# A change to a kernel

A Trainium2 kernel in raw Bass. Each change is traced through the code before it is run; then its result is given, and at the end why.

## The inputs

The reference program's inputs, by name, type and shape:

~~~text
x: float32 [6250, 256]
src: int32 [100000]
dst: int32 [100000]
edge_weight: float32 [100000]
L0_gnn_W0: float32 [256, 256]
L0_gnn_b0: float32 [256]
L0_gnn_g0: float32 [256]
L0_gnn_beta0: float32 [256]
L0_gnn_W1: float32 [256, 256]
L0_gnn_b1: float32 [256]
L0_gnn_g1: float32 [256]
L0_gnn_beta1: float32 [256]
L0_ffn_Wr: float32 [256, 8]
L0_ffn_br: float32 [8]
L0_ffn_ln_g: float32 [8, 256]
L0_ffn_ln_b: float32 [8, 256]
L0_ffn_W1: float32 [8, 256, 1024]
L0_ffn_b1: float32 [8, 1024]
L0_ffn_W2: float32 [8, 1024, 256]
L0_ffn_b2: float32 [8, 256]
L1_gnn_W_self: float32 [256, 256]
L1_gnn_b_self: float32 [256]
L1_gnn_W_msg: float32 [256, 256]
L1_gnn_b_msg: float32 [256]
L1_gnn_ln_gamma: float32 [256]
L1_gnn_ln_beta: float32 [256]
L1_ffn_attention_mask: float32 [8, 1, 1, 512]
L1_ffn_wr: float32 [256, 1]
L1_ffn_br: float32 [1]
L1_ffn_w1: float32 [256, 1024]
L1_ffn_b1: float32 [1024]
L1_ffn_w2: float32 [1024, 256]
L1_ffn_b2: float32 [256]
~~~

## The kernel

This version passes the check below. Parts that the changes do not touch are left out, as marked.

~~~python
from contextlib import ExitStack
import numpy as np
import concourse.bass as bass
from concourse import mybir
ALU = mybir.AluOpType
ACT = mybir.ActivationFunctionType
AX = mybir.AxisListType.X
F32 = mybir.dt.float32
BF16 = mybir.dt.bfloat16
F16 = mybir.dt.float16
U16 = mybir.dt.uint16
I32 = mybir.dt.int32
P = 128
N = 6250
D = 256
KB = D // P
H = 1024
HB = H // P
NT = -(-N // P)
LAST = N - (NT - 1) * P
E = 100000
EC = 784
EROWS = E // EC
ETAIL = E - EROWS * EC
# ... lines 25 to 30 stand in the diff
SGROUPS = 7
SSTEP = SGROUPS * SE
PARTS = ((0, 98), (98, 441), (441, EC))
SENT = PARTS[-1][0]
KEYBITS = 13
NONE = P
LOWBITS = 9
LOW = 1 << LOWBITS
EX = 8
TOP = 2
FT = 256
MOE_TILES = (TOP * N + EX * (FT - 1)) // FT
KEEP = N // 2 - 1
MOD_TILES = -(-KEEP // FT)
EPS = 1e-5
ROUNDS, WAYS = 4, 15
U = 7
STEPS = NT // U
PLACED = (EC - SENT) // NT
assert PLACED * NT == EC - SENT and SENT % SSTEP == 0
assert STEPS * U == NT and EC % SSTEP == 0 and MOE_TILES % 2 == 0
class Chain:
    def __init__(self, eng, sem):
        self.eng, self.sem, self.n, self.base = eng, sem, 0, 0
    def done(self, ins):
        ins.then_inc(self.sem, 1)
        self.n += 1
    def settle(self, but=0):
        self.eng.wait_ge(self.sem, self.base + self.n - but)
    def link(self, ins):
        self.done(ins)
        self.settle()
    def enter(self, i, per):
        self.start, self.per, self.base = self.n, per, i * per
    def leave(self, iterations):
        assert self.n - self.start == self.per, (self.n - self.start, self.per)
        self.n, self.base = self.start + iterations * self.per, 0
def gate(eng, sem, value, passed):
    eng.wait_ge(sem, value)
    eng.sem_inc(passed, 1)
class PoolWait:
    def __init__(self, p, pool, sem):
        self.p, self.pool, self.sem = p, pool, sem
        p.nc.gpsimd.memset(p.idle[:], 0.0).then_inc(sem, 1)
        pool.wait_ge(sem, 1)
    def __call__(self, sem, value, before):
        self.pool.wait_ge(self.sem, before + 1)
        self.pool.wait_ge(sem, value)
        self.p.nc.gpsimd.tensor_tensor(self.p.idle[:, 0:1], self.p.idle[:, 1:2], self.p.idle[:, 1:2],
                                       ALU.add).then_inc(self.sem, 1)
def rows(dram, t, n=P):
    return dram[t * P:t * P + n, :]
def tiles(dram, a, b):
    return dram[a * P:b * P, :].rearrange("(t p) d -> p t d", p=P)
class Program:
    def __init__(self, nc, ctx):
        self.nc, self.ctx, self.names, self.stage = nc, ctx, 0, ""
    def sb(self, name, shape, dt=F32, ctx=None):
        return (ctx or self.ctx).enter_context(self.nc.sbuf_tensor(self.stage + name, shape, dt))
    def ps(self, name, shape, ctx):
        return ctx.enter_context(self.nc.psum_tensor(self.stage + name, shape, F32))
    def sem(self, name, ctx):
        return self.nc.alloc_semaphore(self.stage + name)
def sort_edges_and_normalize(p, io, dram):
    nc = p.nc
    with ExitStack() as ctx:
        key = [p.sb(f"key{k}", [P, EC], I32, ctx) for k in range(2)]
        weight = p.weight1
        win_i = p.sb("win_i", [P, EC], I32, ctx)
        win = p.sb("win", [P, EC], BF16, ctx)
        mask = p.sb("mask", [P, 3, EC], BF16, ctx)
        ones_row = p.sb("ones_row", [P, EC], BF16, ctx)
        pos = p.sb("pos", [P, EC], F32, ctx)
        pos_i = p.sb("pos_i", [P, EC], I32, ctx)
        lane = p.sb("lane", [P, EC], I32, ctx)
        local = p.sb("local_sh", [P, EC], I32, ctx)
        addr = [p.sb("addr0", [P, EC], I32, ctx), p.addr1]
        rec = [p.sb("rec0", [P, EC], I32, ctx), p.rec1]
        count = p.sb("count", [P, NT], F32, ctx)
        room = p.acc[:].rearrange("p t d -> p (t d)")
# ... lines 111 to 115 left out
        spare = p.sb("spare", [P, PLACED], F32, ctx)
# ... lines 117 to 119 left out
        hot = room[:, used:used + PLACED * (NCH + 3 * P) // 2].bitcast(F16).rearrange("p (b c) -> p b c", b=PLACED)
        edge_col, edge_lane = (p.edge_weight[:, k * (EC - SENT):(k + 1) * (EC - SENT)] for k in range(2))
        edge_high, edge_low = (p.edge_row[:, k * (EC - SENT):(k + 1) * (EC - SENT)].bitcast(F32) for k in range(2))
        numbers = p.edge_local[:, 0:NCH // 2].bitcast(F16)
        placed = [p.ps(f"placed{k}", [P, 2, 512], ctx) for k in range(2)]
        b = Binning(p, ctx, NT, NCH)
        psw = [p.ps("psw", [P, 512], ctx), b.psrow[:, 512:1024]]
# ... lines 127 to 138 left out
        def _(pool):
# ... lines 140 to 145 left out
            c.done(nc.gpsimd.iota(p.chunk_no[:], [[1, NCH]], base=0, channel_multiplier=0,
# ... lines 147 to 161 left out
        def _(act):
# ... lines 163 to 169 left out
            with act.Fori(0, STEPS) as i:
                for u in range(U):
                    for j in range(PLACED):
                        n = PLACED * (U * i + u) + j
                        act.wait_ge(s_lane, n + 1)
                        for part, value in enumerate((edge_high, edge_low)):
                            nc.scalar.activation(hot[:, j, NCH + part * P:NCH + (part + 1) * P],
                                                 hot[:, j, NCH + 2 * P:NCH + 3 * P], ACT.Copy,
                                                 scale=value[:, bass.ds(n, 1)]).then_inc(s_scaled, 1)
            act.wait_ge(s_placed, PLACED + EC - SENT + 2)
            nc.scalar.activation(p.edge_local[:, 0:NCH].rearrange("p (b c) -> p b c", b=2),
                                 placed[0][:, :, 0:NCH // 2], ACT.Copy, scale=float(LOW)).then_inc(s_whole, 1)
# ... lines 182 to 220 left out
        def _(pe):
            def place(slot, start=False, stop=False):
                for part in range(2):
                    for half in range(2):
                        mm = nc.tensor.matmul(placed[part][:, half, 0:NCH // 2],
                                              hot[:, slot, NCH + part * P:NCH + (part + 1) * P],
                                              hot[:, slot, half * (NCH // 2):(half + 1) * (NCH // 2)],
                                              start=start, stop=stop)
                return mm
# ... lines 230 to 245 left out
            with pe.Fori(0, STEPS) as i:
# ... lines 247 to 254 left out
        def _(dve):
            c = Chain(dve, s_dve)
            def spread(n, slot):
                dve.wait_ge(s_placed, n + 2)
                at = bass.ds(n, 1)
                nc.vector.tensor_scalar(hot[:, slot, NCH + 2 * P:NCH + 3 * P], numbers[:, 0:P], edge_lane[:, at], None,
                                        ALU.is_equal).then_inc(s_lane, 1)
                nc.vector.tensor_scalar(hot[:, slot, 0:NCH], numbers, edge_col[:, at], None,
# ... lines 263 to 276 left out
            c.done(nc.vector.memset(p.edge_local[:, NCH:], 0.0))
            nc.vector.memset(hot, 0.0).then_inc(s_hot, 1)
            dve.wait_ge(s_hot, 1)
            for k in range(PLACED):
                nc.vector.memset(spare[:, k:k + 1], 0.0).then_inc(s_placed, 1)
            for k in range(2):
# ... lines 283 to 290 left out
                with dve.Fori(0, STEPS) as i:
                    c.enter(i, U)
                    for u in range(U):
# ... lines 294 to 296 left out
                        elif u == 0:
# ... lines 298 to 304 left out
                if k == 1:
                    b.table(dve, c, k, p.tile_of[k])
                    dve.wait_ge(s_placed, PLACED + 1)
                for first, end in PARTS if k == 0 else ((0, EC),):
                    part = slice(first, end)
                    with dve.Fori(0, STEPS) as i:
# ... lines 311 to 354 left out
                if k == 0:
                    b.table(dve, c, k, p.tile_of[k])
# ... lines 357 to 359 left out
            with dve.Fori(0, STEPS) as i:
# ... lines 361 to 367 left out
            whole = p.edge_local[:, 0:NCH].rearrange("p (b c) -> p b c", b=2)
            nc.vector.tensor_tensor(whole, whole, placed[1][:, :, 0:NCH // 2], ALU.add).then_inc(s_whole, 1)
class RowNorm:
    def __init__(self, p, ctx):
# ... lines 372 to 376 left out
        self.half = p.sb(tag + "half", [P, NT], F32, ctx)
# ... lines 378 to 385 left out
    def finish(self, dve, c):
        v, st = self.p.nc.vector, self.stats
        c.done(v.tensor_tensor(self.mean[:], st[:, :, 1], st[:, :, 4], ALU.add))
        c.done(v.tensor_tensor(self.half[:], st[:, :, 1], st[:, :, 4], ALU.subtract))
# ... lines 390 to 392 left out
        c.done(v.tensor_tensor(self.half[:], self.half[:], self.half[:], ALU.mult))
        c.done(v.tensor_scalar(self.var[:], self.var[:], 4.0 / D, None, ALU.mult))
        c.settle()
        c.link(v.tensor_tensor(self.var[:], self.var[:], self.half[:], ALU.add))
# ... lines 397 to 400 left out
    def apply(self, dve, buf, out):
# ... lines 402 to 404 left out
        with dve.Fori(0, STEPS) as i:
# ... lines 406 to 409 left out
    def apply_rest(self, act, buf, out):
        act.wait_ge(self.s_shift, 1)
        with act.Fori(0, STEPS) as i:
# ... lines 413 to 423 left out
def send_steps(sp, made, dram, buf, sem):
    with sp.Fori(0, STEPS) as i:
# ... lines 426 to 429 left out
class Binning:
    def __init__(self, p, ctx, bins, chunks):
# ... lines 432 to 435 left out
        self.start = p.sb(tag + "start", [P, bins], F32, ctx)
        self.total = p.sb(tag + "total", [P, 2 * bins + 2], F32, ctx)
        self.total_i = p.sb(tag + "total_i", [P, bins + 1], I32, ctx)
        self.full = p.sb(tag + "full", [P, bins + 1], F32, ctx)
        self.cum = p.sb(tag + "cum", [P, bins], F32, ctx)
        self.onesb = p.sb(tag + "onesb", [P, bins], F32, ctx)
        self.ended = p.sb(tag + "ended", [P, chunks], F32, ctx)
        self.ps = p.ps(tag + "ps", [P, 512], ctx)
        self.psrow = p.ps(tag + "psrow", [P, 1024], ctx)
        self.s_count = p.sem(tag + "s_count", ctx)
        self.s_sums = p.sem(tag + "s_sums", ctx)
        self.s_whole = p.sem(tag + "s_whole", ctx)
        self.s_cum = p.sem(tag + "s_cum", ctx)
        self.s_ended = p.sem(tag + "s_ended", ctx)
        self.s_row = p.sem(tag + "s_row", ctx)
    def products(self, pe, k, count, s_count):
        p, nc, B = self.p, self.p.nc, self.bins
        pe.wait_ge(s_count, k + 1)
        nc.tensor.matmul(self.ps[:, 0:B], p.before[:], self.count[:], start=True, stop=True)
        nc.tensor.matmul(self.ps[:, 64:64 + B], p.ones[:], self.count[:], start=True, stop=True)
        nc.tensor.matmul(self.ps[0:B, 128:129], self.count[:], p.ones[:, 0:1], start=True, stop=True).then_inc(self.s_sums, 1)
        pe.wait_ge(self.s_whole, k + 1)
        nc.tensor.matmul(self.ps[0:B, 192:193], p.upto[0:B, 0:B], self.full[0:B, B:B + 1],
                         start=True, stop=True).then_inc(self.s_cum, 1)
        pe.wait_ge(self.s_ended, k + 1)
        for a in range(0, self.chunks, 512):
            n = min(512, self.chunks - a)
            last = nc.tensor.matmul(self.psrow[0:1, a:a + n], p.ones[0:B, 0:1], self.ended[0:B, a:a + n],
                                    start=True, stop=True)
        last.then_inc(self.s_row, 1)
    def starts(self, dve, c, k, shift, chunk):
        p, nc, B = self.p, self.p.nc, self.bins
        c.done(nc.vector.memset(self.onesb[:], 1.0))
        c.done(nc.vector.memset(self.total[:], 0.0))
        c.settle()
        dve.wait_ge(self.s_sums, k + 1)
        c.done(nc.vector.tensor_copy(self.start[:], self.ps[:, 0:B]))
        c.done(nc.vector.tensor_scalar(self.total[:, 0:B], self.ps[:, 64:64 + B], float(chunk - 1), None, ALU.add))
        c.done(nc.vector.tensor_scalar(self.total[0:B, B:B + 1], self.ps[0:B, 128:129], float(chunk - 1), None, ALU.add))
        c.settle()
        c.link(nc.vector.tensor_copy(self.total_i[:], self.total[:, 0:B + 1]))
        c.link(nc.vector.tensor_single_scalar(self.total_i[:], self.total_i[:], shift, ALU.arith_shift_right))
        c.link(nc.vector.tensor_copy(self.full[:], self.total_i[:]))
        nc.vector.tensor_tensor_scan(self.cum[:], self.onesb[:], self.full[:, 0:B], 0.0,
                                     ALU.mult, ALU.add).then_inc(self.s_whole, 1)
        dve.wait_ge(self.s_whole, k + 1)
        c.link(nc.vector.tensor_tensor(self.cum[:], self.cum[:], self.full[:, 0:B], ALU.subtract))
        c.link(nc.vector.tensor_scalar(self.cum[:], self.cum[:], float(chunk), -1.0, ALU.mult, ALU.add))
        c.link(nc.vector.tensor_tensor(self.start[:], self.start[:], self.cum[:], ALU.add))
    def table(self, dve, c, k, row):
        p, nc, B, M = self.p, self.p.nc, self.bins, self.chunks
        dve.wait_ge(self.s_cum, k + 1)
        c.link(nc.vector.tensor_copy(self.total[0:B, B + 1:B + 2], self.ps[0:B, 192:193]))
        nc.vector.tensor_scalar(self.ended[0:B, :], p.chunk_no[0:B, 0:M], self.total[0:B, B + 1:B + 2], None,
                                ALU.is_ge).then_inc(self.s_ended, 1)
        dve.wait_ge(self.s_row, k + 1)
        c.link(nc.vector.tensor_scalar(row[0:1, 0:M], self.psrow[0:1, 0:M], float(B - 1), None, ALU.min))
def unpack_table(p, table, fields):
    nc = p.nc
    with ExitStack() as ctx:
        raw = p.sb(f"raw{fields}", [P, QW, fields], I32, ctx)
        loc_i = p.sb(f"loc_i{fields}", [P, QW], I32, ctx)
        s_raw, s_dve = p.sem("s_raw", ctx), p.sem("s_dve", ctx)
        block = ctx.enter_context(nc.Block())
        @block.sync
        def _(sp):
            sp.dma_start(raw[:], table.rearrange("(p q) a -> p q a", p=P)).then_inc(s_raw, 16)
        @block.vector
        def _(dve):
            c = Chain(dve, s_dve)
            dve.wait_ge(s_raw, 16)
            if fields == 1:
                c.link(nc.vector.tensor_tensor(p.edge_local[:], p.edge_local[:], raw[:, :, 0], ALU.add))
                c.link(nc.vector.tensor_copy(raw[:, :, 0], p.edge_local[:]))
            c.done(nc.vector.tensor_single_scalar(p.edge_row[:], raw[:, :, 0], (1 << KEYBITS) - 1, ALU.bitwise_and))
            c.done(nc.vector.tensor_single_scalar(loc_i[:], raw[:, :, 0], KEYBITS, ALU.arith_shift_right))
            if fields == 2:
                c.done(nc.vector.tensor_copy(p.edge_weight[:], raw[:, :, 1].bitcast(F32)))
            c.settle()
            c.link(nc.vector.tensor_copy(p.edge_local[:], loc_i[:]))
# ... lines 516 to 542 stand in the diff
                with eng.Fori(0, STEPE) as i:
                    step(i, 0)
            else:
                with eng.Fori(0, NT // 2) as i:
                    step(i, 2)
                for i in range(NT // 2, STEPE):
                    step(i, NT % 2 if i == NT // 2 else 0)
        @block.scalar
        def _(act):
            def fill(h, c0):
                nc.scalar.activation(row_slot[:, h * EU:(h + 1) * EU], p.edge_row[:, bass.ds(c0, EU)],
                                     ACT.Copy).then_inc(s_rows[h], 1)
            for h in range(GROUPS):
                fill(h, h * EU)
            def step(i, owns):
                for h in range(GROUPS):
                    q = h // 2
# ... lines 560 to 566 stand in the diff
                            act.wait_ge(s_flip, 2 * i + q + 1)
                            nc.scalar.activation(own_flip[:, q, :], ps_flip[q][:, 0:D], ACT.Copy).then_inc(s_copied, 1)
                        else:
                            gate(act, s_own, 2 * i + q + 1, s_taken)
                            nc.scalar.activation(flat(p.xb[:, bass.ds(2 * i + q, 1), :]), ps_own[q][:, 0:D],
                                                 ACT.Copy).then_inc(s_kept, 1)
            over_steps(act, step)
            if own is not None:
# ... lines 575 to 581 stand in the diff
                    for u in range(h * EU, (h + 1) * EU):
                        pool.indirect_dma_start(
                            got[:, u, 0:D], None, source,
                            bass.IndirectOffsetOnAxis(ap=row_slot[:, u:u + 1], axis=0)).then_inc(s_got[h], 16)
# ... lines 586 to 611 stand in the diff
                                                 own_rhs[kb], start=(kb == 0), stop=False)
                            nc.tensor.matmul(ps_own[q][:, 0:D], p.ones[0:1, :], own_bias[:], start=False,
                                             stop=True).then_inc(s_own, 1)
# ... lines 615 to 623 stand in the diff
                if weighted:
                    ins.then_inc(s_built, 1)
                    dve.wait_ge(s_built, built)
# ... lines 627 to 651 stand in the diff
        self.p, self.rhs, self.cols, self.put, self.take, self.then = p, rhs, cols, put, take, then
        n = len(rhs)
        self.slots = p.sb("pr_rows", [P, U, n, D], F32, ctx)
        self.flip = p.sb("pr_flip", [P, U, n * D], F32, ctx)
        self.spare = p.sb("pr_spare", [P, 6], F32, ctx)
        self.ps_flip = [p.ps(f"pr_psflip{i}", [P, 512], ctx) for i in range(4)]
        self.ps_out = [p.ps(f"pr_psout{i}", [P, 512], ctx) for i in range(4)]
        self.s_put, self.s_flip, self.s_copied, self.s_out, self.s_taken = (
            p.sem(f"pr_{x}", ctx) for x in ("s_put", "s_flip", "s_copied", "s_out", "s_taken"))
    def steps(self, eng, tile):
        with eng.Fori(0, STEPS - 1) as i:
            self.i = i
            for u in range(U):
                tile(U * i + u, u, U)
        self.i = STEPS - 1
        for u in range(U):
            tile(U * (STEPS - 1) + u, u, U - 1 - u)
    PUT, FLIP = 4, 2
    def dve(self, dve, c):
        p, n = self.p, len(self.rhs)
        follows = self.then is not None
        def put(t, u):
            for ins in self.put(t, [self.slots[:, u, k, :] for k in range(n)]):
                ins.then_inc(self.s_put, 1)
        for k in range(3):
            p.nc.vector.memset(self.spare[:, k:k + 1], 0.0).then_inc(self.s_taken, 1)
        for t in range(self.PUT):
            put(t, t)
        def tile(t, u, more):
            if u == 0 and follows:
                if isinstance(self.i, int):
                    c.leave(STEPS - 1)
                else:
                    c.enter(self.i, U)
            dve.wait_ge(self.s_out, t + 1)
            self.take(t, self.ps_out[BANK[u]]).then_inc(self.s_taken, 1)
            if more >= self.PUT:
                put(t + self.PUT, (u + self.PUT) % U)
            if follows:
                dve.wait_ge(self.s_taken, t + 4)
                c.done(self.then(t))
        self.steps(dve, tile)
        c.settle()
        dve.wait_ge(self.s_taken, NT + 3)
    def pe(self, pe):
        nc, n = self.p.nc, len(self.rhs)
        def flip(t, u):
            pe.wait_ge(self.s_put, n * t + n)
            pe.wait_ge(self.s_copied, t + 1)
            for k in range(n):
                for kb in range(KB):
                    last = nc.tensor.transpose(self.ps_flip[BANK[u]][:, (k * KB + kb) * P:(k * KB + kb + 1) * P],
                                               self.slots[:, u, k, kb * P:(kb + 1) * P], self.p.ident[:])
            last.then_inc(self.s_flip, 1)
        for t in range(self.FLIP):
            flip(t, t)
        def tile(t, u, more):
            if more >= self.FLIP:
                flip(t + self.FLIP, (u + self.FLIP) % U)
            pe.wait_ge(self.s_copied, t + 4)
            pe.wait_ge(self.s_taken, t + 1)
            for k in range(n):
                for kb in range(KB):
                    last = nc.tensor.matmul(self.ps_out[BANK[u]][:, 0:self.cols],
                                            self.flip[:, u, (k * KB + kb) * P:(k * KB + kb + 1) * P],
                                            self.rhs[k][kb], start=(k + kb == 0), stop=(k == n - 1 and kb == KB - 1))
            last.then_inc(self.s_out, 1)
        self.steps(pe, tile)
    def act(self, act):
        nc, n = self.p.nc, len(self.rhs)
        for k in range(3):
            nc.scalar.activation(self.spare[:, 3 + k:4 + k], self.p.eps[:], ACT.Copy).then_inc(self.s_copied, 1)
        def tile(t, u, more):
            act.wait_ge(self.s_flip, t + 1)
            nc.scalar.activation(self.flip[:, u, :], self.ps_flip[BANK[u]][:, 0:n * D], ACT.Copy).then_inc(self.s_copied, 1)
        self.steps(act, tile)
class Scatter:
    def __init__(self, p, ctx, table, addr, fields):
        self.p, self.table, self.source, self.fields = p, table, addr, fields
        self.addr = p.sb("sc_addr", [P, SSTEP], I32, ctx)
# ... lines 732 to 735 left out
    def run(self, pool, parts):
# ... lines 737 to 752 left out
        for n, (first, end, gate) in enumerate(parts):
            if gate is not None:
# ... lines 755 to 761 left out
            with pool.Fori(first - start - 1, end - start - 1) as k:
# ... lines 763 to 770 left out
def second_scatter(p, ctx):
    return Scatter(p, ctx, p.table1, p.addr1, [p.rec1, p.weight1])
def gnn_dense(p, wk, mean_of_edges, row_bias, gamma, beta, func, residual, copy, scatters):
    nc, v = p.nc, p.nc.vector
    with ExitStack() as ctx:
        deg = p.sb("g_deg", [P, NT], F32, ctx)
        norm, norm2 = RowNorm(p, ctx), RowNorm(p, ctx)
        def put(t, slots):
            a, x = flat(p.acc[:, bass.ds(t, 1), 0:D]), flat(p.xb[:, bass.ds(t, 1), :])
# ... lines 780 to 783 left out
        def take(t, psum):
            plus = row_bias[:] if mean_of_edges else flat(p.xb[:, bass.ds(t, 1), :])
            return v.tensor_tensor(flat(p.acc[:, bass.ds(t, 1), 0:D]), psum[:, 0:D], plus, ALU.add)
        def then(t):
            return norm.take(flat(p.acc[:, bass.ds(t, 1), 0:D]), t)
# ... lines 789 to 795 left out
        if scatters is not None:
# ... lines 797 to 799 left out
        def _(dve):
            c = Chain(dve, s_dve)
            if mean_of_edges:
                c.link(v.tensor_scalar(deg[:], p.acc[:, :, D], 1.0, None, ALU.max))
# ... lines 804 to 806 left out
            def center(t, u):
                v.scalar_tensor_tensor(out=centered[:, u, :], in0=flat(p.acc[:, bass.ds(t, 1), 0:D]),
# ... lines 809 to 817 left out
            def tile(t, u, more):
                x = flat(p.acc[:, bass.ds(t, 1), 0:D])
# ... lines 820 to 822 left out
                if residual is not None:
# ... lines 824 to 827 left out
                if residual is not None:
# ... lines 829 to 836 left out
            if residual is not None:
                c.settle()
                norm2.finish(dve, c)
                norm2.apply(dve, p.acc, p.xb)
# ... lines 841 to 844 left out
        def _(act):
            pr.act(act)
            norm.root(act)
            with act.Fori(0, STEPS) as i:
                for u in range(U):
                    act.wait_ge(s_scaled, U * i + u + 1)
                    out = flat(p.xb[:, bass.ds(U * i + u, 1), :]) if residual is None else active[:, u, :]
                    nc.scalar.activation(out, scaled[:, u, :], func).then_inc(s_active, 1)
            if residual is not None:
                norm2.root(act)
                norm2.apply_rest(act, p.acc, p.xb)
        if scatters is not None:
# ... lines 857 to 859 left out
        if residual is None:
# ... lines 861 to 864 left out
        else:
            @block.sync
            def _(sp):
# ... lines 868 to 870 left out
                with sp.Fori(0, STEPS - 2) as i:
# ... lines 872 to 970 left out
def dispatch(p, into, places, choices, normed):
    nc, v = p.nc, p.nc.vector
    with ExitStack() as ctx:
# ... lines 974 to 981 left out
        def _(dve):
# ... lines 983 to 993 left out
            with dve.Fori(0, STEPS - 1) as i:
# ... lines 995 to 998 left out
        def _(pool):
            ready = PoolWait(p, pool, s_idle)
            with pool.Fori(0, STEPS) as i:
# ... lines 1002 to 1009 left out
def combine(p, source, choices, add_xb, share, norm, sent, normed, last):
    nc, v = p.nc, p.nc.vector
    with ExitStack() as ctx:
        got = p.sb("c_got", [P, U, TOP, D], F32, ctx)
# ... lines 1014 to 1016 left out
        per_tile = choices + int(add_xb) + int(norm is not None)
        s_slot = [s(f"s_slot{u}") for u in range(U)]
        s_got = [s(f"s_got{u}") for u in range(U)]
        block = ctx.enter_context(nc.Block())
        @block.vector
        def _(dve):
# ... lines 1023 to 1028 left out
            with dve.Fori(0, STEPS) as i:
                c.enter(i, U * per_tile)
                for u in range(U):
                    t = U * i + u
                    x = flat(p.acc[:, bass.ds(t, 1), 0:D])
                    if add_xb:
                        c.link(v.tensor_tensor(x, x, flat(p.xb[:, bass.ds(t, 1), :]), ALU.add))
                    dve.wait_ge(s_got[u], 16 * choices * i + 16 * choices)
                    for k in range(choices - 1):
                        c.link(v.scalar_tensor_tensor(out=x, in0=got[:, u, k, :], scalar=share[:, k, bass.ds(t, 1)],
                                                      in1=x, op0=ALU.mult, op1=ALU.add))
                    k = choices - 1
                    c.done(v.scalar_tensor_tensor(out=x, in0=got[:, u, k, :], scalar=share[:, k, bass.ds(t, 1)],
# ... lines 1042 to 1044 left out
                    if norm is not None:
                        c.done(norm.take(x, t))
            c.leave(STEPS)
            if norm is not None:
                c.settle()
                norm.finish(dve, c)
                norm.apply(dve, p.acc, p.xb)
        @block.sync
        def _(sp):
            done_per = U * per_tile
            with sp.Fori(0, STEPS - 1) as i:
                sp.wait_ge(s_dve, done_per * i + done_per)
                sp.dma_start(sent[bass.ds(P * U * i, P * U), :].rearrange("(t p) d -> p t d", p=P),
                             p.acc[:, bass.ds(U * i, U), 0:D]).then_inc(s_sent, 16)
            sp.wait_ge(s_dve, done_per * STEPS)
            first = U * (STEPS - 1)
            sp.dma_start(tiles(sent, first, NT - 1), p.acc[:, first:NT - 1, 0:D]).then_inc(s_sent, 16)
            sp.dma_start(rows(sent, NT - 1, last), p.acc[0:last, NT - 1, 0:D]).then_inc(s_sent, 16)
            sends = STEPS + 1
            if norm is not None:
# ... lines 1065 to 1068 left out
        def _(pool):
            ready = PoolWait(p, pool, s_idle)
            with pool.Fori(0, STEPS) as i:
                for u in range(U):
                    ready(s_slot[u], choices * i + choices, U * i + u)
                    for k in range(choices):
                        pool.indirect_dma_start(got[:, u, k, :], None, source,
                                                bass.IndirectOffsetOnAxis(ap=slot[:, u, k:k + 1], axis=0)).then_inc(s_got[u], 16)
        if norm is not None:
            @block.scalar
            def _(act):
                norm.root(act)
                norm.apply_rest(act, p.acc, p.xb)
def ffn(p, source, result, count, weights, experts, func, scatters):
    nc, v = p.nc, p.nc.vector
    W1, W2, b1, b2 = weights
    with ExitStack() as ctx:
# ... lines 1086 to 1097 left out
        ps_x = p.ps("f_ps_x", [P, KB, FT], ctx)
        ps_h = [p.ps(f"f_ps_h{i}", [P, 512], ctx) for i in range(4)]
        ps_y = [p.ps(f"f_ps_y{i}", [P, 512], ctx) for i in range(2)]
# ... lines 1101 to 1105 left out
        if scatters is not None:
# ... lines 1107 to 1110 left out
        def over_tiles(eng, tile):
            for t in range(2):
                tile(t, t, 0, t == 0, False)
            with eng.Fori(0, pairs) as i:
# ... lines 1115 to 1118 left out
        def expert(eng, t):
            return eng.value_load(p.expert_of[0:1, bass.ds(t, 1)], min_val=0, max_val=EX - 1)
        @block.sync
        def _(sp):
# ... lines 1123 to 1144 left out
            with sp.Fori(0, ahead) as i:
# ... lines 1146 to 1152 left out
        def _(pe):
# ... lines 1154 to 1161 left out
            def tile(t, k, uses, first, last):
# ... lines 1163 to 1165 left out
                for j in range(HB):
                    if not (first and j < 4):
                        pe.wait_ge(s_act, HB * t + j - 3)
                    for kb in range(KB):
                        mm = nc.tensor.matmul(ps_h[j % 4][:, 0:FT], w1[:, wk, kb, j * P:(j + 1) * P], xT[:, kb, :],
                                              start=(kb == 0), stop=(kb == KB - 1))
                    mm.then_inc(s_up, 1)
# ... lines 1173 to 1176 left out
                for j in range(HB):
                    pe.wait_ge(s_act, HB * t + j + 1)
                    for blk in range(2):
                        mm = nc.tensor.matmul(ps_y[blk][:, 0:D], hT[:, k, j, blk * P:(blk + 1) * P], w2[:, wk, j, :],
                                              start=(j == 0), stop=(j == HB - 1))
                mm.then_inc(s_down, 1)
# ... lines 1183 to 1219 left out
        if scatters is not None:
# ... lines 1221 to 1223 left out
def choose_larger_half(p):
    nc, v = p.nc, p.nc.vector
    with ExitStack() as outer:
# ... lines 1227 to 1244 left out
        with ExitStack() as ctx:
# ... lines 1246 to 1253 left out
            ps_n = p.ps("h_ps_n", [P, 512], ctx)
            s_dve, s_n, s_sum = (p.sem("h2_" + n, ctx) for n in ("s_dve", "s_n", "s_sum"))
# ... lines 1256 to 1258 left out
            def _(pe):
                for r in range(2):
                    for n in range(ROUNDS):
                        pe.wait_ge(s_n, (ROUNDS + 1) * r + n + 1)
                        nc.tensor.matmul(ps_n[:, 0:WAYS], p.ones[:], nums[:], start=True, stop=True).then_inc(s_sum, 1)
                    pe.wait_ge(s_n, (ROUNDS + 1) * (r + 1))
                    nc.tensor.matmul(ps_n[:, 0:1], p.ones[:], num, start=True, stop=True).then_inc(s_sum, 1)
                pe.wait_ge(s_n, 2 * ROUNDS + 3)
                nc.tensor.matmul(ps_n[:, 64:64 + NT], p.before[:], tie[:], start=True, stop=True)
                nc.tensor.matmul(ps_n[:, 128:128 + NT], p.ones[:], tie[:], start=True, stop=True).then_inc(s_sum, 1)
                pe.wait_ge(s_n, 2 * ROUNDS + 4)
                nc.tensor.matmul(ps_n[:, 0:1], p.before[:], num, start=True, stop=True).then_inc(s_sum, 1)
            @block.vector
            def _(dve):
# ... lines 1273 to 1288 left out
                def search(r, values, first):
                    c.link(v.memset(at, first))
                    for n in range(ROUNDS):
# ... lines 1292 to 1296 left out
                        dve.wait_ge(s_sum, (ROUNDS + 1) * r + n + 1)
# ... lines 1298 to 1302 left out
                    dve.wait_ge(s_sum, (ROUNDS + 1) * (r + 1))
# ... lines 1304 to 1316 left out
                dve.wait_ge(s_sum, 2 * ROUNDS + 3)
# ... lines 1318 to 1325 left out
                dve.wait_ge(s_sum, 2 * ROUNDS + 4)
# ... lines 1327 to 1341 left out
def build(nc, io, out):
# ... lines 1343 to 1347 left out
    with ExitStack() as ctx:
        p = Program(nc, ctx)
        p.ident, p.before, p.upto, p.ones, p.iota = (p.sb(n, [P, P]) for n in ("ident", "before", "upto", "ones", "iota"))
        p.chunk_no, p.part_no, p.node_no = p.sb("chunk_no", [P, NCH]), p.sb("part_no", [P, 1]), p.sb("node_no", [P, NT])
        p.eps, p.idle = p.sb("eps", [P, 1]), p.sb("idle", [1, 2])
        p.acc, p.xb = p.sb("acc", [P, NT, D + 1]), p.sb("xb", [P, NT, D])
        p.edge_row, p.edge_local, p.edge_weight = p.sb("edge_row", [P, QW], I32), p.sb("edge_local", [P, QW]), p.sb("edge_weight", [P, QW])
        p.addr1, p.rec1, p.weight1 = p.sb("addr1", [P, EC], I32), p.sb("rec1", [P, EC], I32), p.sb("weight1", [P, EC])
# ... lines 1356 to 1363 left out
        p.tile_of = [p.sb(f"tile_of{k}", [1, NCH], I32) for k in range(2)]
# ... lines 1365 to 1400 left out
        stage("half", choose_larger_half)
# ... lines 1402 to 1405 left out
def kernel(**inputs):
# ... lines 1407 to 1410 left out
    for name in INS:
        a = np.ascontiguousarray(inputs[name])
        arrays[f"in_{name}"] = a
        io[name] = nc.dram_tensor(f"in_{name}", a.shape, mybir.dt.from_np(a.dtype), kind="ExternalInput").ap()
    out = nc.dram_tensor("out", (N, D), F32, kind="ExternalOutput").ap()
    build(nc, io, out)
    r = run_bass_kernel_spmd(nc, [arrays], core_ids=[0])
    return r.results[0]["out"]
~~~

## The check

Each version is built for the chip and then run in the instruction-level simulator with its race detector on. The run must end, and the outputs must be finite and agree with the reference within bounds. A version can fail by a data race, a semaphore race, a deadlock, NaN or inf, wrong values, a read of memory that it has not written, or a refusal by the build. The simulator fills memory that was never written with NaN and refuses most reads of bytes that still belong to an earlier tile.

## Change 1, to the kernel above

~~~diff
--- before.py
+++ after.py
@@ -25,6 +25,7 @@
 EU = 8
 GROUPS = 4
 SU = GROUPS * EU
+HALF, QUARTERS = 4, 4
 NCH = -(-((E + NT * (P - 1)) // P) // SU) * SU
 QW = NCH + SU
 SE = 7
@@ -516,27 +517,35 @@
 def sum_over_edges(p, source, order, weighted, own=None):
     nc = p.nc
     with ExitStack() as ctx:
+        cols = D if weighted else D + 1
         row_slot = p.sb("row_slot", [P, SU], I32, ctx)
-        got = p.sb("got", [P, SU, D + 1], F32, ctx)
-        onehot = p.sb("onehot", [P, EU, P], F32, ctx)
-        spare = p.sb("spare", [P, 3], F32, ctx)
-        sums = [p.ps(f"sums{i}", [P, 512], ctx) for i in range(4)]
+        got = p.sb("got", [P, SU, cols], F32, ctx)
+        onehot = p.sb("onehot", [P, QUARTERS * HALF, P], F32, ctx)
+        spare = p.sb("spare", [P, 4], F32, ctx)
+        if weighted:
+            banks = [p.ps(f"sums{i}", [P, 512], ctx) for i in range(4)]
+            sums = [[banks[2 * half + j // 2][:, j % 2 * D:(j % 2 + 1) * D] for j in range(HALF)]
+                    for half in range(2)]
+        else:
+            banks = [p.ps(f"sums{i}", [P, 512], ctx) for i in range(8)]
+            sums = [[banks[half * HALF + j][:, 0:cols] for j in range(HALF)] for half in range(2)]
         s = lambda name: p.sem(name, ctx)
         s_rows = [s(f"s_rows{h}") for h in range(GROUPS)]
         s_got = [s(f"s_got{h}") for h in range(GROUPS)]
-        s_filled = s("s_filled")
-        s_ready, s_built, s_onehot, s_sum, s_added = s("s_ready"), s("s_built"), s("s_onehot"), s("s_sum"), s("s_added")
+        s_added = [s(f"s_added{j}") for j in range(HALF)]
+        s_filled, s_ready, s_built, s_onehot, s_sum = (
+            s("s_filled"), s("s_ready"), s("s_built"), s("s_onehot"), s("s_sum"))
         if own is not None:
             own_rhs, own_biases = own
             own_row, own_flip = p.sb("own_row", [P, 2, D], F32, ctx), p.sb("own_flip", [P, 2, D], F32, ctx)
-            own_bias = p.sb("own_bias", [1, D], F32, ctx)
+            own_bias = p.weight1[0:1, 0:D]
             ps_flip = [p.ps(f"own_ps_flip{q}", [P, 512], ctx) for q in range(2)]
             ps_own = [p.ps(f"own_ps{q}", [P, 512], ctx) for q in range(2)]
             s_put, s_flip, s_copied, s_own, s_taken, s_kept = (
                 s("own_" + x) for x in ("s_put", "s_flip", "s_copied", "s_own", "s_taken", "s_kept"))
         block = ctx.enter_context(nc.Block())
         STEPE = NCH // SU
-        HALF = EU // 2
+        PER = SU // HALF
         assert STEPE > NT // 2
         def over_steps(eng, step):
             if own is None:
@@ -560,7 +569,7 @@
                     if h % 2 == 0 and q < owns:
                         nc.scalar.activation(own_row[:, q, :], flat(p.xb[:, bass.ds(2 * i + q, 1), :]),
                                              ACT.Copy).then_inc(s_put, 1)
-                    act.wait_ge(s_sum, SU * i + (h + 1) * EU)
+                    act.wait_ge(s_sum, PER * i + 2 * h + 2)
                     fill(h, SU * i + SU + h * EU)
                     if q < owns:
                         if h % 2 == 0:
@@ -575,7 +584,8 @@
                 act.wait_ge(s_kept, NT)
         @block.gpsimd
         def _(pool):
-            pool.wait_ge(s_ready, 1)
+            if not weighted:
+                pool.wait_ge(s_ready, 1)
             with pool.Fori(0, STEPE) as i:
                 for h in range(GROUPS):
                     gate(pool, s_rows[h], i + 1, s_filled)
@@ -586,26 +596,27 @@
         @block.tensor
         def _(pe):
             pe.wait_ge(s_ready, 1)
-            if own is not None:
-                pe.wait_ge(s_ready, 2)
             def step(i, owns):
-                for h in range(GROUPS):
-                    pe.wait_ge(s_got[h], 16 * EU * i + 16 * EU)
-                    for u in range(EU):
-                        n = h * EU + u
-                        if u % HALF == 0:
-                            pe.wait_ge(s_onehot, 2 * GROUPS * i + 2 * h + u // HALF + 1)
-                        pe.wait_ge(s_added, SU * i + n + 1)
-                        nc.tensor.matmul(sums[n % 4][:, 0:D + 1], onehot[:, u, :], got[:, n, :],
-                                         start=True, stop=True).then_inc(s_sum, 1)
+                for k in range(PER):
+                    if k % 2 == 0:
+                        pe.wait_ge(s_got[k // 2], 16 * EU * i + 16 * EU)
+                    pe.wait_ge(s_onehot, PER * i + k + 1)
+                    pe.wait_ge(s_added[HALF - 1], PER * i + k + 1)
+                    for j in range(HALF):
+                        n = k * HALF + j
+                        mm = nc.tensor.matmul(sums[k % 2][j], onehot[:, (k % QUARTERS) * HALF + j, :], got[:, n, :],
+                                              start=True, stop=True)
                         q = n // (SU // 2)
                         if n % (SU // 2) == 3 and q < owns:
+                            mm.then_inc(s_sum, 1)
                             pe.wait_ge(s_put, 2 * i + q + 1)
                             for kb in range(KB):
                                 last = nc.tensor.transpose(ps_flip[q][:, kb * P:(kb + 1) * P],
                                                            own_row[:, q, kb * P:(kb + 1) * P], p.ident[:])
                             last.then_inc(s_flip, 1)
-                        if n % (SU // 2) == 10 and q < owns:
+                        elif j == HALF - 1:
+                            mm.then_inc(s_sum, 1)
+                        if n % (SU // 2) == 11 and q < owns:
                             pe.wait_ge(s_copied, 2 * i + q + 1)
                             for kb in range(KB):
                                 nc.tensor.matmul(ps_own[q][:, 0:D], own_flip[:, q, kb * P:(kb + 1) * P],
@@ -615,9 +626,8 @@
             over_steps(pe, step)
         @block.vector
         def _(dve):
-            nc.vector.memset(got[:, :, D:D + 1], 1.0).then_inc(s_ready, 1)
-            def build(half, c, built):
-                out = onehot[:, half * HALF:(half + 1) * HALF, :]
+            def build(k, c, built):
+                out = onehot[:, k * HALF:(k + 1) * HALF, :]
                 number = p.iota[:].unsqueeze(1).to_broadcast([P, HALF, P])
                 local = p.edge_local[:, bass.ds(c, HALF)].unsqueeze(2).to_broadcast([P, HALF, P])
                 ins = nc.vector.tensor_tensor(out, number, local, ALU.is_equal)
@@ -627,25 +637,31 @@
                     weight = p.edge_weight[:, bass.ds(c, HALF)].unsqueeze(2).to_broadcast([P, HALF, P])
                     ins = nc.vector.tensor_tensor(out, out, weight, ALU.mult)
                 ins.then_inc(s_onehot, 1)
-            build(0, 0, 1)
-            for _i in range(3):
-                nc.vector.memset(spare[:, _i:_i + 1], 0.0).then_inc(s_added, 1)
-            nc.vector.memset(p.acc[:], 0.0).then_inc(s_added, 1)
-            if own is not None:
+            if weighted:
                 nc.vector.tensor_tensor(own_bias[:], own_biases[0][0:1, :], own_biases[1][0:1, :],
                                         ALU.add).then_inc(s_ready, 1)
-            with dve.Fori(0, NCH // EU) as g:
+            else:
+                nc.vector.memset(got[:, :, D:D + 1], 1.0).then_inc(s_ready, 1)
+            for k in range(QUARTERS):
+                build(k, k * HALF, k + 1)
+            nc.vector.memset(spare[:], 0.0).then_inc(s_added[HALF - 1], 1)
+            nc.vector.memset(p.acc[:], 0.0).then_inc(s_added[HALF - 1], 1)
+            with dve.Fori(0, NCH // (QUARTERS * HALF)) as g:
                 _, tile_regs = nc.values_load_multi_w_load_instructions(
-                    p.tile_of[order][0:1, bass.ds(EU * g, EU)], (mybir.EngineType.DVE,), min_val=0, max_val=NT - 1,
+                    p.tile_of[order][0:1, bass.ds(QUARTERS * HALF * g, QUARTERS * HALF)], (mybir.EngineType.DVE,),
+                    min_val=0, max_val=NT - 1,
                     skip_runtime_bounds_check_because="the table counts the tiles that ended, and is cut at NT - 1")
-                build(1, EU * g + HALF, 2 * g + 2)
-                for u in range(EU):
-                    dve.wait_ge(s_sum, EU * g + u + 1)
-                    dve.wait_ge(s_added, EU * g + u + 4)
-                    a = p.acc[:, bass.ds(tile_regs[u], 1), :].rearrange("p a d -> p (a d)")
-                    nc.vector.tensor_tensor(a, a, sums[u % 4][:, 0:D + 1], ALU.add).then_inc(s_added, 1)
-                    if u == HALF - 1:
-                        build(0, EU * g + EU, 2 * g + 3)
+                for k in range(QUARTERS):
+                    turn = dve.snap(QUARTERS * g + k + 1)
+                    dve.wait_ge(s_sum, turn)
+                    for j in range(HALF):
+                        if j == 0:
+                            dve.wait_ge(s_added[HALF - 1], turn + 1)
+                        else:
+                            dve.wait_ge(s_added[j - 1], turn)
+                        a = p.acc[:, bass.ds(tile_regs[k * HALF + j], 1), 0:cols].rearrange("p a d -> p (a d)")
+                        nc.vector.tensor_tensor(a, a, sums[k % 2][j], ALU.add).then_inc(s_added[j], 1)
+                    build(k, QUARTERS * HALF * (g + 1) + k * HALF, QUARTERS * (g + 1) + k + 1)
 BANK = [0, 1, 2, 0, 1, 2, 3]
 class Project:
     def __init__(self, p, ctx, rhs, cols, put, take, then):
~~~

### Trace

1. Hunks in order.
- Constants: `HALF, QUARTERS = 4, 4` become global.
- Set-up: `got` is `cols` wide, `onehot` has 16 slots, `spare` 4 columns. `sums` is a 2×4 table over 4 banks (weighted) or 8. `s_added` becomes four semaphores, and `own_bias` moves into `p.weight1[0:1, 0:D]`. `PER = SU // HALF` = 8 replaces the local HALF.
- ACT: its wait on `s_sum` is rescaled.
- Pool: it waits for `s_ready` only when unweighted.
- PE: turns of four matmuls, one `s_sum` increment per turn; the own product moves from n%16 = 10 to 11.
- - DVE start: `build` takes a quarter; there are four initial builds, two memsets and, when weighted, the bias add (unweighted, the memset of `got`'s column D).
- DVE loop: 16 tile registers per trip, four turns of four adds, one build per turn.

2. Constants. NT = 49, and (100000 + 49·127)//128 = 829, rounded up to a multiple of 32: NCH = 832. STEPE = 26, QW = 864. The DVE loop makes 832/16 = 52 trips of 4 turns, 208 turns; PE makes 26·8 = 208. These agree.

3. `s_sum`. Does every turn increment exactly once? At n%16 = 3 (k = 0 or 4, j = 3) with `q < owns` the first branch increments; otherwise `elif j == HALF - 1` does. The own block at n%16 = 11 is a separate `if`, and there the `elif` has already fired. ACT waits for `PER * i + 2 * h + 2`: group h is turns 2h and 2h+1, so h = 0 at i = 0 needs 2 and h = 3 at i = 25 needs 208. The increment sits on the last of four matmuls; the Trainium skill's TensorE page says MATMULs complete in program order, so it covers all four. `fill` overwriting `row_slot` and the next gather overwriting `got` stay behind it.

4. `onehot`. Four initial builds bring `s_onehot` to 4. PE turn T waits for T+1 and reads slots (T%4)·4 to +3. Turn T on DVE ends with `build(k, ...)` into quarter T%4, behind `dve.wait_ge(s_sum, turn)` with turn = T+1. So T = 0 rewrites slots 0 to 3 only after PE's turn 0, and turn 4 waits for 5, which that build supplies. Edge start: g = 0, k = 0 gives 16, the edges of turn 4. At g = 51, k = 3 it is 832+12 = 844, ending at 848 ≤ 864. `edge_local` and `edge_weight` are filled over all QW columns by `unpack_table`. `built` runs 1..4, then 4(g+1)+k+1 = 5, 6, …, so the in-place multiply waits for its own comparison.

5. `s_added`. The memsets of `spare` and `acc` bring `s_added[3]` to 2; the others begin at 0. PE turn 0 waits for 1, turn 1 for 2, turn 2 for 3, which needs turn 0's j = 3 add. In general turn T needs turn T−2 finished. Does that cover j = 0..2? Add j waits for `s_added[j - 1]` ≥ T+1, which is met only once add j−1 of turn T completes. Add 0 waits for `s_added[3]` ≥ T+2, met after turn T−1's last add, or at T = 0 by the acc memset. All adds form one chain, so equal tile numbers cause no stale read of `acc`. Middle trip g = 10, k = 2: T = 42, turn = 43; `s_added[3]` must be 44 = 2+42. Last: T = 207 needs 209 = 2+207. The order closes.

6. PSUM banks. Weighted, `banks[2 * half + j // 2]` gives half 0 banks 0 and 1, half 1 banks 2 and 3. While DVE reads turn T's half, PE can be in turn T+1 only, on the other half: turn T+2 waits for T's last add. So no bank is shared at once. Two outputs of 256 fp32 fill 2 KiB exactly. Does the second `start=True` harm the first? The skill's PSUM page says it clears bits, not data, and each group is one matmul; nothing accumulates. With own there are 4+2+2 = 8 banks; unweighted takes 8 with 257 columns each. Would unweighted with own need 12? The calls are left out, but the non-mean branch of `gnn_dense` reads `xb` as the own projection and the mean branch reads `acc[:, :, D]`, so own belongs to weighted.

7. Deadlock with the own path. i = 0, q = 0: ACT issues `s_put` before its `s_sum` wait; PE at k = 0 transposes. ACT waits for `s_sum` 2 (k = 1), fills, waits for `s_flip`, and copies. PE at k = 2, j = 3 waits for `s_copied`; k = 1 is already behind it. ACT at h = 1 waits for 4, reached at k = 3 after the own product. For q = 1 the places are k = 4 and k = 6; ACT at h = 2 waits for 6, reached at k = 5, before k = 6. Step 24 with one own and step 25 with none take the same counts. No cycle.

8. `s_ready`. Weighted: the bias add increments once and PE waits for 1, so the removed wait for 2 is not missed. `got` has no ones column, hence Pool need not wait. Unweighted: the memset of column D increments and both wait. `acc` is cleared in full and weighted adds touch `0:cols`; the non-mean dense branch printed reads 0:D.

9. `own_bias` in `weight1`. Does someone still need row 0? `second_scatter` reads `p.weight1`, feeding table1; the weighted sum needs `edge_weight`, which `unpack_table` loads with fields == 2 from a scattered table. The calls in build are left out, but that data dependence puts the scatter first. DVE writes bytes 0 to 1023 of partition 0 before PE's `s_ready`. Both matmul operands start at partition 0; legal.

10. Space. `onehot` grows 4096 bytes; weighted drops 128 from `got` and 1024 from the bias. The printed persistent tensors are about 133 KB and this stage about 45 KB, against about 208 KiB; the weights are left out, so the total cannot be formed.

11. Builder matters. Each trip makes sixteen tile values plus four `snap` values on DVE, against eight values before; the register budget is not printed. Three more semaphores per call are small, though the running total is not visible. Each add has one PSUM input, and `acc` with a unit middle dim flattens as before.

12. The riskiest new access is PE overwriting a half whose last reader is DVE; `pe.wait_ge(s_added[HALF - 1], PER * i + k + 1)` closes it through the chained adds. Counts, banks and slots all close; the remaining doubt is registers and space in unprinted lines. The forecast is a pass.

Verdict before the run: it passes the check (chance of passing: 83 in 100).

### Result

The version passed the check. It also gave the right result on a Trainium2 chip.

## Why change 1 passed

A near version failed with a data race:

~~~text
PsumBankConflict: PSUM bank conflict (core 0): DVE READ(sum2_sums0) and the earlier PE WRITE(sum2_sums0) both use PSUM bank 0, partitions 0-31, and nothing orders them: the earlier instruction is PE instruction #5688 and engine DVE is only synchronized with PE instructions through #5685.
Prior Instruction I-12140 :  PE Matmult wait:S[sum2_s_added3]>=R[PE_tmp_12136] out=[dt.float32@sum2_sums0_set+256:[[512, 128], [1, 256]]] in=[dt.float32@sum2_got_set+1024:[[8192, 128], [1, 256]], dt.float32@sum2_onehot_set+512:[[2048, 128], [1, 128]]] start_tensor_calc=True stop_tensor_calc=True tile_size=(128, 128) tile_position=(0, 0) 
[cut]
~~~

From that version to this one:

~~~diff
--- before.py
+++ after.py
@@ -525,5 +525,6 @@
         if weighted:
             banks = [p.ps(f"sums{i}", [P, 512], ctx) for i in range(4)]
-            sums = [[banks[j][:, half * D:(half + 1) * D] for j in range(HALF)] for half in range(2)]
+            sums = [[banks[2 * half + j // 2][:, j % 2 * D:(j % 2 + 1) * D] for j in range(HALF)]
+                    for half in range(2)]
         else:
             banks = [p.ps(f"sums{i}", [P, 512], ctx) for i in range(8)]
~~~

The change could most easily have broken where PE writes the sums of the next turn while DVE still adds those of the current one. PE may run one turn ahead: `pe.wait_ge(s_added[HALF - 1], PER * i + k + 1)` lets turn T start once turn T−2's last add is done, since the two memsets give the first 2 counts. So turns T and T+1 must share no bank. `banks[2 * half + j // 2]` gives even turns `sums0` and `sums1`, odd turns `sums2` and `sums3`. Within a turn, DVE's `dve.wait_ge(s_sum, turn)` follows the turn's last matmul.

The near version had `banks[j][:, half * D:(half + 1) * D]`, so both halves of a bank belonged to consecutive turns. Its message names a PE write to `sum2_sums0_set+256`, the odd half's j = 0, against a DVE read of `sum2_sums0`, with nothing ordering them; a read of the even half is likely, as the read's columns are not printed. DVE was synchronized only through #5685, the write being #5688.

The deciding rule is the PSUM page's: two engines may not access one bank × quadrant at once, disjoint columns included. The message names bank 0, partitions 0-31, which is one such bank × quadrant. The near version on a chip: not run.

The trace in hindsight. The forecast was right. Step 6 decided it: it put turn T and turn T+1 on different banks and tied reuse to turn T+2's wait; the near run confirms that this was the live risk. Recounted: 832 chunks, 26 PE steps, 52 DVE trips, 208 turns, and a last add wait of 209 all hold. Steps 6, 8 and 9 inferred from printed code, the calls being left out, that own goes with the weighted form and that the scatter of `weight1` comes first; steps 10 and 11 left space, registers and the semaphore total open. The pass settles that the build accepted space, registers and semaphores, and that the checker found no race on `weight1`; the right result on the chip agrees.

To carry over. When sums are regrouped so that PE may run a turn ahead of the engine reading PSUM, check that consecutive turns use different banks, not merely different columns of one bank.
